# A change to a kernel

A Trainium2 kernel in raw Bass. Each change is traced through the code before it is run; then its result is given, and at the end why.

## The inputs

From the reference program:

~~~python
kernel_name = 'mk_adaln_ffn_d2_seqx_r4_f05c13'
~~~

The reference program's inputs, by name, type and shape:

~~~text
x: float32 [4, 512, 512]
fside_BxSxS_0: float32 [4, 512, 512]
cond_512: float32 [4, 128]
L0_cond_w: float32 [512]
L0_cond_u: float32 [512]
L0_ffn_gate_w: float32 [2048, 512]
L0_ffn_up_w: float32 [2048, 512]
L0_ffn_down_w: float32 [512, 2048]
L1_cond_w: float32 [512]
L1_cond_u: float32 [512]
L1_ffn_router_w: float32 [512, 8]
L1_ffn_Wa: float32 [8, 512, 128]
L1_ffn_Wb: float32 [8, 128, 512]
~~~

## The kernel

This version passes the check below. Parts that the changes do not touch are left out, as marked.

~~~python
import math
from contextlib import ExitStack
import numpy as np
import concourse.bass as bass
from concourse import mybir
FP32 = mybir.dt.float32
FP16 = mybir.dt.float16
FP8R = mybir.dt.float8e5
ALU = mybir.AluOpType
# ... lines 10 to 16 stand in the diff
    steps = [(u, n // 2 if n < 10 and n % 2 == 0 else None) for n, u in enumerate(weight_units(0))]
    return steps + [(("y", i), None) for i in range(4)]
def batch_steps(weights, following):
    steps, n = [], 0
# ... lines 21 to 34 stand in the diff
    KC = C // P
    NT = T // P
    I = gate_w.shape[0]
    NQ = I // 512
    NE, _, RANK = moe_a.shape
    BLK = 32
    NBLK = 512 // BLK
    assert (NT, KC, NQ, RANK) == (4, 4, 4, P)
    FP8_MAX = 448.0
    EPS = 1e-30
    E30 = float(np.exp(np.float32(30.0)))
    DOWN20 = 2.0 ** -20
    LEAST = 1.125 * 2.0 ** -6
    KY, KW, KH, KM = 8, 10, 10, 8
    PRO = first_steps()
    HEAD = batch_steps(True, True)
    MID = batch_steps(False, True)
    LAST = batch_steps(False, False)
    U_HEAD = len(PRO)
    U_MID = U_HEAD + len(HEAD)
    LM = len(MID)
    def units_before(b):
        return U_HEAD if isinstance(b, int) and b == 0 else (b - 1) * LM + U_MID
# ... lines 58 to 66 left out
    with ctx:
# ... lines 68 to 71 left out
        wg = sb("wg", [P, 2, NQ, KC, 512], FP16)
        wu = sb("wu", [P, 2, NQ, KC, 512], FP16)
        wd = sb("wd", [P, 2, NQ, 4, C], FP16)
# ... lines 75 to 79 left out
        ek = sb("ek", [P, 2, T])
# ... lines 81 to 87 left out
        yT = sb("yT", [P, 2, KC, T], FP16)
# ... lines 89 to 117 left out
        wa = parts_of(wg)[:, :, 0:KC * NE * RANK].rearrange("p a (k n) -> p a k n", k=KC)
        wb = parts_of(wu)[:, :, 0:NE * C].rearrange("p a (e n) -> p a e n", e=NE)
        def raw_at(w, part, at):
            return parts_of(w)[:, part, at:at + 2048].bitcast(FP32)
        wa_raw = [raw_at(w, part, 4096) for w in (wg, wu) for part in range(2)]
# ... lines 123 to 146 left out
        ps_gate, ps_up, ps_t, ps_m = bank("ps_gate"), bank("ps_up"), bank("ps_t"), bank("ps_m")
# ... lines 148 to 156 left out
        s_xnat = sem("s_xnat")
# ... lines 158 to 162 left out
        s_th = sem("s_th")
        s_ek = sem("s_ek")
        s_eu = sem("s_eu")
        s_cd = sem("s_cd")
        s_ln = sem("s_ln")
        s_rd = sem("s_rd")
        s_ytr = sem("s_ytr")
        s_ysrc = sem("s_ysrc")
        s_gate = sem("s_gate")
        s_up = sem("s_up")
        s_silu = sem("s_silu")
        s_h = sem("s_h")
# ... lines 175 to 186 left out
        s_lo = sem("s_lo")
# ... lines 188 to 206 left out
        s_e1 = sem("s_e1")
        s_m = sem("s_m")
        s_mhi = sem("s_mhi")
        s_mlo = sem("s_mlo")
        s_e2 = sem("s_e2")
        s_out = sem("s_out")
        s_outd = sem("s_outd")
        NCD = 15
        NRT = 16
        def part_of(unit, k, part):
            if unit[0] == "w":
                _, m, q, r = unit
                return (wg, wu, wd)[m][:, part, q, :, P * r:P * r + P]
            if unit[0] == "y":
# ... lines 221 to 226 stand in the diff
        def _(sp):
            def load_weight(u, unit):
                _, m, q, r = unit
                if u >= 4:
                    sp.wait_ge(s_qp, u - 3)
                rows = w_drams[m][P * (4 * q + r):P * (4 * q + r + 1), :] if m < 2 else \
                    w_drams[m][P * r:P * (r + 1), 512 * q:512 * (q + 1)]
                sp.dma_start(src[:, u % 4, :], rows).then_inc(s_wload[u % 4], 16)
            def load_cond(j, b, source):
                if not (isinstance(j, int) and j == 0):
                    sp.wait_ge(s_ftr, j * KC)
                    sp.wait_ge(s_xtr, j * KC)
                sp.dma_start(f_nat[:, :, :], f_t[b]).then_inc(s_fnat, 16)
                sp.dma_start(x_nat[:, :, :], source[b]).then_inc(s_xnat, 16)
            def load_residual(j, b, source, done, value):
                if done is not None:
                    sp.wait_ge(done, value)
# ... lines 244 to 246 left out
            for n, (w, u) in enumerate(((w0, u0), (w1, u1))):
# ... lines 248 to 252 left out
            units = [unit for unit, _ in PRO + HEAD]
            for u in range(4):
                load_weight(u, units[u])
            load_residual(0, 0, x_t, None, 0)
            for u in range(4, U_MID):
                if u == U_HEAD:
                    load_cond(1, 1, x_t)
                if units[u][0] == "w":
                    load_weight(u, units[u])
# ... lines 262 to 272 left out
            sp.wait_ge(s_up, 16 * NB - 4)
# ... lines 274 to 291 left out
        def _(pool):
# ... lines 293 to 297 left out
            nc.gpsimd.affine_select(out=ident[:, :], in_=ident[:, :], compare_op=ALU.not_equal, fill=1.0,
                                    base=0, pattern=[[-1, P]], channel_multiplier=1).then_inc(s_const, 1)
            nc.gpsimd.affine_select(out=onehot[:, :, :], in_=onehot[:, :, :], compare_op=ALU.not_equal, fill=1.0,
                                    base=0, pattern=[[-1, NE], [0, P]], channel_multiplier=1).then_inc(s_const, 1)
            nc.gpsimd.affine_select(out=lower[:, :, :], in_=lower[:, :, :], compare_op=ALU.is_gt, fill=0.0,
                                    base=0, pattern=[[1, NE], [-1, NE]], channel_multiplier=0).then_inc(s_const, 1)
# ... lines 304 to 307 left out
            def normalise(u, k, unit):
                pool.wait_ge(s_rinv, u + 1)
                if not (isinstance(u, int) and u < 4):
# ... lines 311 to 313 left out
            def dequantise(u, k):
                pool.wait_ge(s_nq, u + 1)
                at = blocks(qp[:, k % 4, :])
                nc.gpsimd.tensor_tensor(at, at, spread(scale[:, k % 4, :]), ALU.mult).then_inc(s_deq, 1)
            def cond_a(j):
                pool.wait_ge(s_eu, j + 1)
                if not isinstance(j, int):
                    nc.gpsimd.tensor_tensor(gap[:, 1:2], nleast[:, 0:1], nleast[:, 0:1], ALU.add)
                nc.gpsimd.tensor_scalar(eu[:, :], eu[:, :], E30, None, ALU.min).then_inc(s_pu, 1)
                pool.wait_ge(s_pu, j * 2 + 1)
                pool.wait_ge(s_cd, j * NCD + 1)
                nc.gpsimd.tensor_tensor(fT[:, :], eu[:, :], fT[:, :], ALU.mult).then_inc(s_pu, 1)
            def run(steps, base, k0, j0):
                for k, (unit, piece) in enumerate(steps):
# ... lines 328 to 335 stand in the diff
                run(MID, units_before(b), U_MID, b * KC + KC)
            uL = units_before(NB - 1)
            run(LAST, uL, U_MID, NB * KC)
            for n in range(16 - HALF, 16):
                dequantise(uL + n, U_MID + n)
            def low(b, e):
                pool.wait_ge(s_mhi, b * NE + (e + 1))
                nc.gpsimd.tensor_tensor(mT[:, e % 2, 1, :], ms[:, e % 2, :], mT[:, e % 2, 0, :], ALU.subtract)\
# ... lines 344 to 352 stand in the diff
            experts(NB - 1, False)
        @block.scalar
        def _(act):
            act.wait_ge(s_csum, 1)
            nc.scalar.activation(tf[:, :], csum[:, :], ACT.Sigmoid).then_inc(s_tf, 1)
            act.wait_ge(s_par, 5 * 16)
            nc.scalar.activation(ew[:, :, :], wv[:, :, :], ACT.Exp).then_inc(s_dw, 1)
            act.wait_ge(s_dw, 1)
            nc.scalar.activation(dw[:, :, :], ew[:, :, :], ACT.Exp, scale=-1.0).then_inc(s_dw, 1)
            def cond_x(j, c):
                act.wait_ge(s_ftr, j + 1)
# ... lines 364 to 369 stand in the diff
                act.wait_ge(s_fT, j + 1)
# ... lines 371 to 376 stand in the diff
                nc.scalar.activation(rd[:, :], rd[:, :], ACT.Exp, scale=-1.0).then_inc(s_rd, 1)
            def piece_of(layer, j0, c):
                if c < KC:
                    cond_x(j0 + c, c)
                if c > 0:
                    cond_ln(j0 + (c - 1), c - 1)
                if c < KC:
                    cond_e(layer, j0 + c, c)
            def high(u, k, unit, g0):
                act.wait_ge(s_tr, u + 1)
                if unit[0] == "h":
                    n = 4 * unit[1] + unit[2]
                    if not (isinstance(g0, int) and g0 + n < 2):
                        act.wait_ge(s_down, g0 + n - 1)
                nc.scalar.activation(part_of(unit, k, 0), ps_t[:, :].rearrange("p (k t) -> p k t", k=4), ACT.Copy,
                                     scale=-(2.0 ** power_of[unit[0]]))\
                    .then_inc(s_hi, 1)
            def carry(u):
                if not isinstance(u, int):
# ... lines 396 to 405 left out
            def own(u, k, unit, g0, y0):
                if unit[0] == "h":
                    n = 4 * unit[1] + unit[2]
                    act.wait_ge(s_gate, g0 + n + 1)
                    if not (isinstance(g0, int) and g0 + n < 2):
                        act.wait_ge(s_h, g0 + n - 1)
                    nc.scalar.activation(silu[:, n % 2, :], ps_gate[:, :], ACT.Silu, scale=2.0 ** -(KY + KW))\
                        .then_inc(s_silu, 1)
                if unit[0] == "y":
                    act.wait_ge(s_ytr, y0 + unit[1] + 1)
                    act.wait_ge(s_qp, u - 3)
                    nc.scalar.activation(src[:, k % 4, :], ps_m[:, :], ACT.Copy).then_inc(s_ysrc, 1)
            def run(steps, base, k0, before, g0, y0, j0, layer=0):
                units = before + [unit for unit, _ in steps]
# ... lines 420 to 434 stand in the diff
            def split_high(dst, raw, landed, part_free=None):
                act.wait_ge(landed, 16)
                nc.scalar.activation(dst, raw, ACT.Copy, scale=2.0 ** KM).then_inc(s_whi, 1)
            run(LAST, uL, U_MID, tail, gL, 4 * NB, 4 * NB, 1)
            high(uL + 13, U_MID + 13, ("h", 3, 1), gL)
            round_constant(uL + 15, U_MID + 15)
            def squares(b):
                act.wait_ge(s_cd, (b + NB + 1) * KC * NCD)
                nc.scalar.activation(sq[:, :, :], y_ch[:, :, :], ACT.Square).then_inc(s_sq, 1)
            def y_high(b):
                nc.scalar.activation(yT[:, 0, :, :], y_ch[:, :, :], ACT.Copy, scale=2.0 ** KM).then_inc(s_yhi, 1)
            def router(b):
                act.wait_ge(s_rt, b * NRT + 1)
# ... lines 448 to 452 left out
            def spread_copy(b, e):
                act.wait_ge(s_cb, b * NE + (e + 1))
                if e >= 2 or not (isinstance(b, int) and b == 0):
                    act.wait_ge(s_m, b * NE + (e - 1))
                nc.scalar.activation(cbs[:, e % 2, :], ps_t[:, :], ACT.Copy).then_inc(s_cbs, 1)
            def expert_high(b, e):
                act.wait_ge(s_m, b * NE + (e + 1))
                if e >= 2 or not (isinstance(b, int) and b == 0):
                    act.wait_ge(s_e2, b * NE + (e - 1))
                nc.scalar.activation(mT[:, e % 2, 0, :], ms[:, e % 2, :], ACT.Copy).then_inc(s_mhi, 1)
            def experts(b, following):
                spread_copy(b, 0)
                for e in range(NE):
                    if e + 1 < NE:
                        spread_copy(b, e + 1)
# ... lines 468 to 473 stand in the diff
                    act.wait_ge(s_e1, b * NE + NE)
                    y_high(b + 1)
                    router(b + 1)
            for k in range(KC):
                split_high(wa[:, 0, k, :], wa_raw[k], s_wa[k])
            high(uL + 14, U_MID + 14, ("h", 3, 2), gL)
            act.wait_ge(s_qp, uL + 16)
            squares(0)
            act.wait_ge(s_up, 16 * NB)
            y_high(0)
            high(uL + 15, U_MID + 15, ("h", 3, 3), gL)
            for k in range(4):
                split_high(wb[:, 0, 2 * k:2 * k + 2, :].rearrange("p e n -> p (e n)"), wb_raw[k], s_wb[k])
# ... lines 487 to 492 left out
        def _(dve):
            v = nc.vector
            n = [0]
            def link(ins):
                n[0] += 1
                ins.then_inc(s_prep, 1)
# ... lines 499 to 507 left out
            for layer in range(2):
                link(v.tensor_tensor(dec[:, layer], dw[:, layer].unsqueeze(2).to_broadcast([P, KC, NB]),
# ... lines 510 to 516 left out
            def cond_a(layer, j, c, b):
                at = j * NCD
                e = ek[:, c % 2, :]
                e_back = ek[:, c % 2, ::-1]
                dd = dec[:, layer, c, bass.ds(b, 1)].to_broadcast([P, T])
                g = gb[:, layer, c, bass.ds(b, 1)]
                k = kb[:, layer, c, bass.ds(b, 1)]
                def did(ins):
                    ins.then_inc(s_cd, 1)
                dve.wait_ge(s_ek, j + 1)
                did(v.scalar_tensor_tensor(out=ekv[:, :], in0=e, scalar=E30, in1=fT[:, :],
                                           op0=ALU.min, op1=ALU.mult))
                did(v.tensor_scalar(e, e, E30, None, ALU.min))
                dve.wait_ge(s_cd, at + 1)
                did(v.tensor_tensor_scan(fwd_n[:, :], dd, ekv[:, :], 0.0, ALU.mult, ALU.add))
                dve.wait_ge(s_cd, at + 2)
                did(v.tensor_tensor_scan(fwd_d[:, :], dd, e, 0.0, ALU.mult, ALU.add))
                dve.wait_ge(s_cd, at + 3)
                did(v.tensor_tensor(ini[:, 0:1], fwd_n[:, T - 1:T], g, ALU.mult))
                dve.wait_ge(s_cd, at + 4)
                did(v.tensor_tensor(ini[:, 1:2], fwd_d[:, T - 1:T], g, ALU.mult))
                dve.wait_ge(s_cd, at + 6)
                did(v.tensor_tensor_scan(e_back, dd, fwd_d[:, ::-1], ini[:, 1:2], ALU.mult, ALU.add))
                did(v.tensor_tensor_scan(ekv[:, ::-1], dd, fwd_n[:, ::-1], ini[:, 0:1], ALU.mult, ALU.add))
                dve.wait_ge(s_pu, j * 2 + 2)
                dve.wait_ge(s_cd, at + 7)
                did(v.scalar_tensor_tensor(out=fwd_d[:, :], in0=e, scalar=k, in1=eu[:, :],
                                           op0=ALU.mult, op1=ALU.add))
                dve.wait_ge(s_cd, at + 9)
# ... lines 546 to 558 stand in the diff
                v.scalar_tensor_tensor(out=fwd_d[:, :], in0=fwd_d[:, :], scalar=2.0, in1=rd[:, :],
                                       op0=ALU.subtract, op1=ALU.mult).then_inc(s_cd, 1)
                dve.wait_ge(s_cd, at + 14)
                if c == 0:
                    y_free()
                v.scalar_tensor_tensor(out=y_ch[:, c, :], in0=num[:, :], scalar=ncb[:, bass.ds(b, 1)],
                                       in1=fwd_d[:, :], op0=ALU.mult, op1=ALU.mult).then_inc(s_cd, 1)
            def piece_of(layer, j0, c, b, y_free):
                if c > 0:
                    cond_b(layer, j0 + (c - 1), c - 1, b, y_free)
                if c < KC:
                    cond_a(layer, j0 + c, c, b)
            def blocks(ap):
                return ap.rearrange("p (n k) -> p n k", k=BLK)
            def low(u, k, unit):
                dve.wait_ge(s_hi, u + 1)
                v.scalar_tensor_tensor(out=part_of(unit, k, 1), in0=ps_t[:, :].rearrange("p (k t) -> p k t", k=4),
                                       scalar=-(2.0 ** power_of[unit[0]]), in1=part_of(unit, k, 0),
                                       op0=ALU.mult, op1=ALU.subtract).then_inc(s_lo, 1)
# ... lines 578 to 587 left out
            def largest(u, k, unit, g0, y0, loads):
                if unit[0] == "h":
                    m = 4 * unit[1] + unit[2]
                    dve.wait_ge(s_silu, g0 + m + 1)
                    dve.wait_ge(s_up, g0 + m + 1)
                    v.scalar_tensor_tensor(out=src[:, k % 4, :], in0=ps_up[:, :], scalar=2.0 ** -(KY + KW),
                                           in1=silu[:, m % 2, :], op0=ALU.mult, op1=ALU.mult).then_inc(s_h, 1)
                    dve.wait_ge(s_h, g0 + m + 1)
                elif unit[0] == "y":
                    dve.wait_ge(s_ysrc, y0 + unit[1] + 1)
                else:
                    loads[k % 4] += 16
                    dve.wait_ge(s_wload[k % 4], loads[k % 4])
                v.tensor_reduce(amax[:, k % 2, :], blocks(src[:, k % 4, :]), AX.X, ALU.max,
                                apply_absolute_value=True).then_inc(s_amax, 1)
            def scales(u, k):
                dve.wait_ge(s_amax, u + 1)
                if not (isinstance(u, int) and u < 4):
# ... lines 606 to 617 left out
            def run(steps, base, k0, before, g0, y0, j0, b, loads, layer=0, y_free=None, sums=None):
                units = before + [unit for unit, _ in steps]
                nb = len(before)
                for k, (unit, piece) in enumerate(steps):
                    n, at = k0 + k, base + k
                    if n >= HALF:
                        round_up(at - HALF, n - HALF)
                    if unit[0] == "h":
                        low(at - BACK, n - BACK, units[nb + k - BACK])
                    else:
                        largest(at, n, unit, g0, y0, loads)
                    if n >= HALF:
                        round_off(at - HALF, n - HALF)
                    if unit[0] == "h":
                        largest(at, n, unit, g0, y0, loads)
                    scales(at, n)
# ... lines 634 to 648 stand in the diff
            uL, gL = units_before(NB - 1), 16 * (NB - 1)
            run(LAST, uL, U_MID, tail, gL, 4 * NB, 4 * NB, 0, loads, layer=1,
                y_free=lambda: dve.wait_ge(s_ytr, 4 * NB), sums=NB - 2)
            def split_low(dst, raw, high_, n):
                dve.wait_ge(s_whi, n)
                v.scalar_tensor_tensor(out=dst, in0=raw, scalar=2.0 ** KM, in1=high_,
                                       op0=ALU.mult, op1=ALU.subtract).then_inc(s_wlo, 1)
            def y_low(b):
                dve.wait_ge(s_yhi, b + 1)
                v.scalar_tensor_tensor(out=yT[:, 1, :, :].rearrange("p k t -> p (k t)"),
                                       in0=y_ch[:, :, :].rearrange("p k t -> p (k t)"), scalar=2.0 ** KM,
                                       in1=yT[:, 0, :, :].rearrange("p k t -> p (k t)"),
                                       op0=ALU.mult, op1=ALU.subtract).then_inc(s_ylo, 1)
            def router(b):
                at = b * NRT
                m = [0]
                def did(ins):
                    m[0] += 1
                    ins.then_inc(s_rt, 1)
                    dve.wait_ge(s_rt, at + m[0])
# ... lines 669 to 671 left out
                did(v.tensor_scalar(ssq[:, :], lgs[:, :, NE], 1e-24, None, ALU.max))
                dve.wait_ge(s_sqrt, b + 1)
                did(v.reciprocal(nr1[:, :], nrm[:, :]))
                did(v.tensor_tensor(nr1[:, :], nr1[:, :], ssq[:, :], ALU.mult))
                did(v.tensor_tensor(nr1[:, :], nr1[:, :], nrm[:, :], ALU.add))
                did(v.reciprocal(nr2[:, :], nr1[:, :]))
                did(v.scalar_tensor_tensor(out=lg[:, :, :], in0=lgs[:, :, 0:NE], scalar=2.0,
                                           in1=nr2[:, :].unsqueeze(2).to_broadcast(over_e),
                                           op0=ALU.mult, op1=ALU.mult))
                did(v.tensor_reduce(mx[:, :], lg[:, :, :], AX.X, ALU.max))
                did(v.tensor_tensor(lg[:, :, :], lg[:, :, :], mx[:, :].unsqueeze(2).to_broadcast(over_e),
                                    ALU.subtract))
                dve.wait_ge(s_exp, b + 1)
                did(v.tensor_reduce(zz[:, :], pe_[:, :, :], AX.X, ALU.add))
                did(v.reciprocal(mx[:, :], zz[:, :]))
                did(v.tensor_tensor(pe_[:, :, :], pe_[:, :, :], mx[:, :].unsqueeze(2).to_broadcast(over_e),
# ... lines 688 to 699 left out
                did(v.tensor_reduce(cnt[:, :, :], gt[:, :, :, :], AX.X, ALU.add))
                did(v.scalar_tensor_tensor(out=cmb[:, :, :], in0=cnt[:, :, :], scalar=1.5, in1=pe_[:, :, :],
                                           op0=ALU.is_lt, op1=ALU.mult))
                did(v.tensor_reduce(zz[:, :], cmb[:, :, :], AX.X, ALU.add))
                did(v.reciprocal(mx[:, :], zz[:, :]))
                did(v.tensor_tensor(cmb[:, :, :], cmb[:, :, :], mx[:, :].unsqueeze(2).to_broadcast(over_e),
                                    ALU.mult))
                assert m[0] == NRT
            ps_e = (ps_gate, ps_up)
            def expert(b, e):
                dve.wait_ge(s_e1, b * NE + (e + 1))
                dve.wait_ge(s_cbs, b * NE + (e + 1))
                if e >= 2 or not (isinstance(b, int) and b == 0):
                    dve.wait_ge(s_mlo, b * NE + (e - 1))
                v.scalar_tensor_tensor(out=ms[:, e % 2, :], in0=ps_e[e % 2][:, :], scalar=2.0 ** -KM,
                                       in1=cbs[:, e % 2, :], op0=ALU.mult, op1=ALU.mult).then_inc(s_m, 1)
            def finish(b):
                dve.wait_ge(s_xres, (b + NB) * 16 + 16)
                dve.wait_ge(s_e2, b * NE + NE)
                for i in range(NT):
                    v.scalar_tensor_tensor(out=x_res[:, i, :], in0=ps_o[i][:, :], scalar=2.0 ** -(2 * KM),
                                           in1=x_res[:, i, :], op0=ALU.mult, op1=ALU.add).then_inc(s_out, 1)
            def y_used(b):
                def wait():
                    dve.wait_ge(s_lgt, b + 1)
                    dve.wait_ge(s_ylo, b + 1)
                    dve.wait_ge(s_sq, b + 1)
                return wait
# ... lines 728 to 735 stand in the diff
                finish(b)
            low(uL + 13, U_MID + 13, ("h", 3, 1))
            for n in (14, 15):
                round_up(uL + n, U_MID + n)
                round_off(uL + n, U_MID + n)
            for k in range(KC):
                split_low(wa[:, 1, k, :], wa_raw[k], wa[:, 0, k, :], k + 1)
            low(uL + 14, U_MID + 14, ("h", 3, 2))
            y_low(0)
            low(uL + 15, U_MID + 15, ("h", 3, 3))
            for k in range(4):
                e2 = slice(2 * k, 2 * k + 2)
                split_low(wb[:, 1, e2, :].rearrange("p e n -> p (e n)"), wb_raw[k],
                          wb[:, 0, e2, :].rearrange("p e n -> p (e n)"), KC + k + 1)
# ... lines 750 to 754 left out
                experts(b, True)
            experts(NB - 1, False)
        @block.tensor
        def _(pe):
            t = nc.tensor
            pe.wait_ge(s_const, 7)
            def split_product(bank_, lhs, rhs, nk, first, last, done=None):
                for k in range(nk):
                    for n, (a, c) in enumerate(((0, 0), (0, 1), (1, 0))):
                        ins = t.matmul(bank_, lhs(a, k), rhs(c, k), start=first and k == 0 and n == 0,
                                       stop=last and k == nk - 1 and n == 2)
                if done is not None:
                    ins.then_inc(done, 1)
            def transpose4(bank_, tiles, done):
# ... lines 769 to 792 stand in the diff
                    pe.wait_ge(s_x1, (b - 1) * NT + (i + 1))
# ... lines 794 to 801 stand in the diff
                    pe.wait_ge(s_lo, u)
                transpose4(ps_t, [qp[:, k % 4, P * n:P * n + P] for n in range(4)], s_tr)
# ... lines 804 to 817 stand in the diff
                            pe.wait_ge(s_cd, (j0 + KC) * NCD)
                            pe.wait_ge(s_th, j0 + KC)
                        else:
                            pe.wait_ge(s_ysrc, y0 + i)
# ... lines 822 to 857 stand in the diff
            ps_e = (ps_gate, ps_up)
            def router(b):
                pe.wait_ge(s_rwl, 16)
                pe.wait_ge(s_sq, b + 1)
                if isinstance(b, int) and b == 0:
                    pe.wait_ge(s_lo, uL + 16)
                else:
                    pe.wait_ge(s_cbs, b * NE)
                for i in range(NT):
                    for k in range(KC):
                        t.matmul(ps_t[:, 16 * i:16 * i + NE], y_ch[:, k, P * i:P * i + P], rw[:, k, :],
                                 start=k == 0, stop=k == KC - 1)
                    for k in range(KC):
                        ins = t.matmul(ps_t[:, 16 * i + NE:16 * i + NE + 2], sq[:, k, P * i:P * i + P], ones[:, :],
                                       start=k == 0, stop=k == KC - 1)
                ins.then_inc(s_lgt, 1)
            def combine(b):
                pe.wait_ge(s_rt, b * NRT + NRT)
                for i in range(NT):
                    ins = t.transpose(ps_t[0:NE, P * i:P * i + P], cmb[:, i, :], ident[:, :])
                ins.then_inc(s_ctr, 1)
# ... lines 879 to 884 left out
            def first(b, e):
                if e < 2 and isinstance(b, int) and b == 0:
                    pe.wait_ge(s_silu if e == 0 else s_h, 16 * NB)
                else:
                    pe.wait_ge(s_m, b * NE + (e - 1))
                split_product(ps_e[e % 2][:, :], lambda a, k: wa[:, a, k, RANK * e:RANK * e + RANK],
                              lambda c, k: yT[:, c, k, :], KC, True, True, s_e1)
            def second(b, e):
                pe.wait_ge(s_mlo, b * NE + (e + 1))
                for i in range(NT):
                    if e == 0:
                        if isinstance(b, int) and b == 0:
                            pe.wait_ge(s_x1, NB * NT)
                        else:
                            pe.wait_ge(s_out, (b - 1) * NT + (i + 1))
                    for n, (a, c) in enumerate(((0, 0), (0, 1), (1, 0))):
                        ins = t.matmul(ps_o[i][:, :], mT[:, e % 2, a, P * i:P * i + P], wb[:, c, e, :],
                                       start=e == 0 and n == 0, stop=e == NE - 1 and n == 2)
                ins.then_inc(s_e2, 1)
            def batch(b, following):
                pe.wait_ge(s_ylo, b + 1)
                first(b, 0)
                combine(b)
                spread(b, 0)
                for e in range(NE):
                    if e + 1 < NE:
# ... lines 911 to 917 stand in the diff
            router(0)
            down(uL + 14, 3, 2, NB - 1)
            down(uL + 15, 3, 3, NB - 1)
            pe.wait_ge(s_wlo, 8)
            batch(0, True)
            with pe.Fori(1, NB - 1) as b:
                batch(b, True)
            batch(NB - 1, False)
_INS = ['x', 'fside_BxSxS_0', 'cond_512', 'L0_cond_w', 'L0_cond_u', 'L0_ffn_gate_w', 'L0_ffn_up_w', 'L0_ffn_down_w',
        'L1_cond_w', 'L1_cond_u', 'L1_ffn_router_w', 'L1_ffn_Wa', 'L1_ffn_Wb']
def kernel(**inputs):
    import numpy as _np
    import concourse.bacc as _bacc
# ... lines 931 to 934 left out
    for name in _INS:
        a = _np.ascontiguousarray(inputs[name])
        arrays[f"in_{name}_dram"] = a
        args.append(nc.dram_tensor(f"in_{name}_dram", a.shape, _mybir.dt.from_np(a.dtype), kind="ExternalInput").ap())
    shape = inputs["x"].shape
    args.append(nc.dram_tensor("out_0_dram", shape, _mybir.dt.float32, kind="ExternalOutput").ap())
# ... lines 941 to 943 left out
~~~

## The check

Each version is built for the chip and then run in the instruction-level simulator with its race detector on. The run must end, and the outputs must be finite and agree with the reference within bounds. A version can fail by a data race, a semaphore race, a deadlock, NaN or inf, wrong values, a read of memory that it has not written, or a refusal by the build. The simulator fills memory that was never written with NaN and refuses most reads of bytes that still belong to an earlier tile.

## Change 1, to the kernel above

~~~diff
--- before.py
+++ after.py
@@ -10,7 +10,8 @@
 ACT = mybir.ActivationFunctionType
 AX = mybir.AxisListType
 HALF, BACK = 2, 3
-Y_AT = (7, 3, 2, 1)
+PIECES = {0: 0, 3: 1, 6: 2, 9: 3, 11: 4}
+Y_AT = (7, 5, 3, 1)
 def weight_units(q):
     return [("w", m, q, r) for m in range(3) for r in range(4)]
 def first_steps():
@@ -21,14 +22,20 @@
     for q in range(4):
         more = weight_units(q + 1) if weights and q < 3 else []
         for i in range(4):
-            steps.append((("h", q, i), n // 3 if n % 3 == 0 and n < 15 else None))
+            steps.append((("h", q, i), PIECES.get(n)))
             steps += [(u, None) for u in more[3 * i:3 * i + 3]]
-            if following and q == 3 and i == 0:
-                steps.append((("y", 0), None))
+            if following and q == 3:
+                steps.append((("y", i), None))
             n += 1
-    if following:
-        steps += [(("y", i), None) for i in range(1, 4)]
     return steps
+def products(steps):
+    plan = {k: [] for k in range(len(steps))}
+    at = [k for k, (unit, _) in enumerate(steps) if unit[0] == "h"]
+    nexts = at[1:] + ([len(steps)] if steps[-1][0][0] == "y" else [])
+    for n, k in enumerate(nexts):
+        plan[max(at[n], k - 2) if at else k - 1].append(("gate", n + 1 if at else 16))
+        plan[k - 1].append(("up", n + 1 if at else 16))
+    return plan
 def adaln_ffn(nc, x, f, cond, w0, u0, gate_w, up_w, down_w, w1, u1, router_w, moe_a, moe_b, out):
     NB, T, C = x.shape
     P = 128
@@ -221,6 +228,7 @@
                 return yT[:, part, :, P * unit[1]:P * unit[1] + P]
             n = 4 * unit[1] + unit[2]
             return hT[:, n % 2, part, :, :]
+        tail = [("y", 2), ("h", 3, 3), ("y", 3)]
         power_of = {"w": KW, "y": KY, "h": KH}
         block = ctx.enter_context(nc.Block())
         @block.sync
@@ -328,8 +336,8 @@
                     if k0 + k >= HALF:
                         dequantise(base + (k - HALF), k0 + k - HALF)
                     normalise(base + k, k0 + k, unit)
-                    if piece is not None and piece < KC:
-                        cond_a(j0 + piece)
+                    if k > 0 and steps[k - 1][1] in range(KC):
+                        cond_a(j0 + steps[k - 1][1])
             run(PRO, 0, 0, 0)
             run(HEAD, U_HEAD, U_HEAD, KC)
             with pool.Fori(1, NB - 1) as b:
@@ -344,9 +352,9 @@
                     .then_inc(s_mlo, 1)
             def experts(b, following):
                 for e in range(NE):
-                    if following and e < KC:
-                        cond_a((b + (NB + 1)) * KC + e)
                     low(b, e)
+                    if following and 1 <= e <= KC:
+                        cond_a((b + (NB + 1)) * KC + (e - 1))
             experts(0, True)
             with pool.Fori(1, NB - 1) as b:
                 experts(b, True)
@@ -364,6 +372,7 @@
                 if not (isinstance(j, int) and j == 0):
                     act.wait_ge(s_cd, (j - 1) * NCD + 11)
                 nc.scalar.activation(fT[:, :], ps_m[:, :], ACT.Copy).then_inc(s_fT, 1)
+            def cond_tanh(j, c):
                 act.wait_ge(s_xtr, j + 1)
                 nc.scalar.activation(th[:, c % 2, :], ps_m[:, :], ACT.Tanh, scale=0.5).then_inc(s_th, 1)
             def cond_e(layer, j, c):
@@ -371,6 +380,7 @@
                 nc.scalar.activation(ek[:, c % 2, :], fT[:, :], ACT.Exp).then_inc(s_ek, 1)
                 nc.scalar.activation(eu[:, :], fT[:, :], ACT.Exp, bias=uv[:, layer, c:c + 1]).then_inc(s_eu, 1)
             def cond_ln(j, c):
+                nc.scalar.preload_act_table_set("natural_log_exp_and_others")
                 act.wait_ge(s_cd, j * NCD + 10)
                 nc.scalar.activation(rd[:, :], ek[:, c % 2, :], ACT.Ln).then_inc(s_ln, 1)
                 act.wait_ge(s_ln, j + 1)
@@ -420,15 +430,16 @@
                 nb = len(before)
                 for k, (unit, piece) in enumerate(steps):
                     if k0 + k >= BACK:
-                        high(base + (k - BACK), k0 + k - BACK, units[nb + k - BACK], g0)
+                        high(base + (k - BACK), k0 + k - BACK, units[nb + k - BACK], g0 if k >= BACK else g0 - 16)
                     if k0 + k >= 1:
                         round_constant(base + (k - 1), k0 + k - 1)
                     own(base + k, k0 + k, unit, g0, y0)
+                    if k > 0 and steps[k - 1][1] in range(KC):
+                        cond_tanh(j0 + steps[k - 1][1], steps[k - 1][1])
                     if piece is not None:
                         piece_of(layer, j0, piece)
-            tail = [("y", 1), ("y", 2), ("y", 3)]
             run(PRO, 0, 0, [], 0, 0, 0)
-            run(HEAD, U_HEAD, U_HEAD, tail, 0, 4, 4)
+            run(HEAD, U_HEAD, U_HEAD, [("y", 1), ("y", 2), ("y", 3)], 0, 4, 4)
             with act.Fori(1, NB - 1) as b:
                 run(MID, units_before(b), U_MID, tail, b * 16, b * 4 + 4, b * 4 + 4)
             uL, gL = units_before(NB - 1), 16 * (NB - 1)
@@ -468,6 +479,8 @@
                     if following and e == NE - 1:
                         squares(b + 1)
                     expert_high(b, e)
+                    if following and 1 <= e <= KC:
+                        cond_tanh((b + (NB + 1)) * KC + (e - 1), e - 1)
                     if following and e <= KC:
                         piece_of(1, (b + (NB + 1)) * KC, e)
                 if following:
@@ -546,13 +559,15 @@
                 did(v.tensor_scalar(e, fwd_d[:, :], 1e-8, None, ALU.max))
                 did(v.scalar_tensor_tensor(out=num[:, :], in0=ekv[:, :], scalar=k, in1=fT[:, :],
                                            op0=ALU.mult, op1=ALU.add))
+            def cond_b(layer, j, c, b, y_free):
+                at = j * NCD
+                e = ek[:, c % 2, :]
+                def did(ins):
+                    ins.then_inc(s_cd, 1)
                 dve.wait_ge(s_th, j + 1)
                 dve.wait_ge(s_cd, at + 11)
                 did(v.scalar_tensor_tensor(out=num[:, :], in0=th[:, c % 2, :], scalar=1.0, in1=num[:, :],
                                            op0=ALU.add, op1=ALU.mult))
-            def cond_b(layer, j, c, b, y_free):
-                at = j * NCD
-                e = ek[:, c % 2, :]
                 dve.wait_ge(s_rd, j + 1)
                 v.tensor_tensor(fwd_d[:, :], e, rd[:, :], ALU.mult).then_inc(s_cd, 1)
                 dve.wait_ge(s_cd, at + 13)
@@ -634,15 +649,14 @@
                     if unit[0] != "h" and n >= BACK:
                         low(at - BACK, n - BACK, units[nb + k - BACK])
                     inverses(at, n)
-                    if sums is not None and k == 1:
+                    if sums is not None and k == 2:
                         for i in range(NT):
                             sum_x1(sums, i)
-                    if piece is not None:
-                        piece_of(layer, j0, piece, b, y_free)
-            tail = [("y", 1), ("y", 2), ("y", 3)]
+                    if k > 0 and steps[k - 1][1] is not None:
+                        piece_of(layer, j0, steps[k - 1][1], b, y_free)
             loads = [0] * 4
             run(PRO, 0, 0, [], 0, 0, 0, 0, loads, y_free=lambda: None)
-            run(HEAD, U_HEAD, U_HEAD, tail, 0, 4, 4, 1, loads, y_free=lambda: dve.wait_ge(s_ytr, 4))
+            run(HEAD, U_HEAD, U_HEAD, [("y", 1), ("y", 2), ("y", 3)], 0, 4, 4, 1, loads, y_free=lambda: dve.wait_ge(s_ytr, 4))
             with dve.Fori(1, NB - 1) as b:
                 run(MID, units_before(b), U_MID, tail, b * 16, b * 4 + 4, b * 4 + 4, b + 1, loads,
                     y_free=lambda: dve.wait_ge(s_ytr, b * 4 + 4), sums=b - 1)
@@ -728,8 +742,8 @@
             def experts(b, following):
                 for e in range(NE):
                     expert(b, e)
-                    if following and e <= KC:
-                        piece_of(1, (b + (NB + 1)) * KC, e, b + 1, y_used(b))
+                    if following and 1 <= e <= KC + 1:
+                        piece_of(1, (b + (NB + 1)) * KC, e - 1, b + 1, y_used(b))
                 if following:
                     y_low(b + 1)
                     router(b + 1)
@@ -769,24 +783,23 @@
                 for i, tile in enumerate(tiles):
                     ins = t.transpose(bank_[:, P * i:P * i + P], tile, ident[:, :])
                 ins.then_inc(done, 1)
-            def cond_a(j, c, bank_free):
+            def cond_f(j, c, bank_free):
                 if c == 0:
                     pe.wait_ge(s_fnat, (j // KC) * 16 + 16 if isinstance(j, int) else j * 4 + 16)
-                    pe.wait_ge(s_xnat, (j // KC) * 16 + 16 if isinstance(j, int) else j * 4 + 16)
                 bank_free(j)
                 transpose4(ps_m, [f_nat[:, i, P * c:P * c + P] for i in range(NT)], s_ftr)
+            def cond_x(j, c):
+                if c == 0:
+                    pe.wait_ge(s_xnat, ((j // KC) * 16 + 16) if isinstance(j, int) else j * 4 + 16)
                 pe.wait_ge(s_fT, j + 1)
                 transpose4(ps_m, [x_nat[:, i, P * c:P * c + P] for i in range(NT)], s_xtr)
-            def gate_up(g, q, i):
-                lhs = lambda a, k: yT[:, a, k, P * i:P * i + P]
+            def product(what, g, n):
+                q, i = n // 4 % 4, n % 4
+                w, bank_, read, done = (wg, ps_gate, s_silu, s_gate) if what == "gate" else (wu, ps_up, s_h, s_up)
                 if not (isinstance(g, int) and g == 0):
-                    pe.wait_ge(s_silu, g)
-                split_product(ps_gate[:, :], lhs, lambda c, k: wg[:, c, q, k, :], KC, True, True,
-                              s_gate)
-                if not (isinstance(g, int) and g == 0):
-                    pe.wait_ge(s_h, g)
-                split_product(ps_up[:, :], lhs, lambda c, k: wu[:, c, q, k, :], KC, True, True,
-                              s_up)
+                    pe.wait_ge(read, g)
+                split_product(bank_[:, :], lambda a, k: yT[:, a, k, P * i:P * i + P],
+                              lambda c, k: w[:, c, q, k, :], KC, True, True, done)
             def down(u, q, i, b):
                 pe.wait_ge(s_lo, u + 1)
                 if q == 0 and not (isinstance(b, int) and b == 0):
@@ -794,8 +807,6 @@
                 n = (4 * q + i) % 2
                 split_product(ps_o[i][:, :], lambda a, k: hT[:, n, a, k, :], lambda c, k: wd[:, c, q, k, :],
                               4, q == 0, q == NQ - 1, s_down)
-            def ready_y(base, i):
-                return base - Y_AT[i] + 1
             def parts(u, k):
                 pe.wait_ge(s_deq, u + 1)
                 if not (isinstance(u, int) and u == 0):
@@ -804,14 +815,8 @@
             def run(steps, base, k0, before, g0, y0, j0, b, ready):
                 units = before + [unit for unit, _ in steps]
                 nb = len(before)
+                plan = products(steps)
                 for k, (unit, piece) in enumerate(steps):
-                    if unit[0] == "h":
-                        _, q, i = unit
-                        if b is not None and isinstance(b, int) and b == 0:
-                            pe.wait_ge(s_lo, ready[unit])
-                        elif q == 0:
-                            pe.wait_ge(s_lo, ready_y(base, i))
-                        gate_up(g0 + (4 * q + i), q, i)
                     if unit[0] == "y":
                         i = unit[1]
                         if i == 0:
@@ -822,36 +827,41 @@
                         transpose4(ps_m, [y_ch[:, c, P * i:P * i + P] for c in range(KC)], s_ytr)
                     if k0 + k >= HALF:
                         parts(base + (k - HALF), k0 + k - HALF)
-                    if k0 + k >= BACK:
-                        past = units[nb + k - BACK]
-                        if past[0] == "h":
-                            down(base + (k - BACK), past[1], past[2], b)
+                    for what, n in plan[k]:
+                        if what == "gate":
+                            if n in ready:
+                                pe.wait_ge(s_lo, base + ready[n])
+                            product(what, g0 + n, n)
                     if piece is not None and piece < KC:
                         def free(j, c=piece):
                             if c > 0:
                                 pe.wait_ge(s_th, j)
                             elif not (isinstance(y0, int) and y0 == 0):
                                 pe.wait_ge(s_ysrc, y0)
-                        cond_a(j0 + piece, piece, free)
-            order = {unit: n for n, (unit, _) in enumerate(PRO + HEAD) if unit[0] == "w"}
-            ready = {}
-            for unit, _ in HEAD:
-                if unit[0] == "h":
-                    _, q, i = unit
-                    need = max(order[("w", m, q, r)] for m in range(2) for r in range(4)) + 1
-                    ready[unit] = max(need, ready_y(U_HEAD, i) if i else U_HEAD - 3)
-            order_d = {q: max(order[("w", 2, q, r)] for r in range(4)) + 1 for q in range(NQ)}
-            for n, (unit, _) in enumerate(HEAD):
-                if unit[0] == "h":
-                    assert order_d[unit[1]] <= U_HEAD + n + 1
-                    assert ready[unit] <= U_HEAD + n - (BACK - 1)
-            tail = [("y", 1), ("y", 2), ("y", 3)]
-            run(PRO, 0, 0, [], 0, 0, 0, 0, None)
-            run(HEAD, U_HEAD, U_HEAD, tail, 0, 4, 4, 0, ready)
+                        cond_f(j0 + piece, piece, free)
+                    if k > 0 and steps[k - 1][1] in range(KC):
+                        cond_x(j0 + steps[k - 1][1], steps[k - 1][1])
+                    if k0 + k >= BACK:
+                        past = units[nb + k - BACK]
+                        if past[0] == "h":
+                            down(base + (k - BACK), past[1], past[2], b if k >= BACK else b - 1)
+                    for what, n in plan[k]:
+                        if what == "up":
+                            product(what, g0 + n, n)
+            places = {unit: n for n, (unit, _) in enumerate(HEAD)}
+            ready_pro = {16: U_HEAD - 3}
+            ready_head = {i: i - 3 for i in range(1, 4)}
+            for q in range(1, NQ):
+                ready_head[4 * q] = max(places["w", m, q, r] for m in range(2) for r in range(4)) + 1
+            ready_head[16] = len(HEAD) - Y_AT[0] + 1
+            ready_mid = {i: 1 - Y_AT[i] for i in range(1, 4)}
+            ready_mid[16] = LM - Y_AT[0] + 1
+            run(PRO, 0, 0, [], -16, 0, 0, 0, ready_pro)
+            run(HEAD, U_HEAD, U_HEAD, [("y", 1), ("y", 2), ("y", 3)], 0, 4, 4, 0, ready_head)
             with pe.Fori(1, NB - 1) as b:
-                run(MID, units_before(b), U_MID, tail, b * 16, b * 4 + 4, b * 4 + 4, b, None)
+                run(MID, units_before(b), U_MID, tail, b * 16, b * 4 + 4, b * 4 + 4, b, ready_mid)
             uL, gL = units_before(NB - 1), 16 * (NB - 1)
-            run(LAST, uL, U_MID, tail, gL, 4 * NB, 4 * NB, NB - 1, None)
+            run(LAST, uL, U_MID, tail, gL, 4 * NB, 4 * NB, NB - 1, ready_mid)
             parts(uL + 14, U_MID + 14)
             down(uL + 13, 3, 1, NB - 1)
             parts(uL + 15, U_MID + 15)
@@ -911,7 +921,9 @@
                         first(b, e + 1)
                         spread(b, e + 1)
                     if following and e < KC:
-                        cond_a((b + (NB + 1)) * KC + e, e, lambda j: pe.wait_ge(s_th, j))
+                        cond_f((b + (NB + 1)) * KC + e, e, lambda j: pe.wait_ge(s_th, j))
+                    if following and 1 <= e <= KC:
+                        cond_x((b + (NB + 1)) * KC + (e - 1), e - 1)
                     if following and e == NE - 1:
                         router(b + 1)
                     second(b, e)
~~~

### Trace

1. Hunks in order.
 - Constants: `PIECES` and `Y_AT` (7,5,3,1).
 - `batch_steps`: y units interleave with h(3,i). `products` plans gate and up.
 - `tail` becomes y2, h33, y3.
 - Pool: `cond_a` runs one step later in `run`, and in experts after `low` with e-1.
 - ACT: `cond_x` splits off `cond_tanh` (ps_m, th, s_xtr, s_th). `cond_ln` gains a table preload. `high` uses `g0 - 16` for k < BACK. Experts gain `cond_tanh` for e-1.
 - DVE: the s_cd operation number 12 moves from `cond_a` to `cond_b`. Pieces come one step later. Sums move to k == 2.
 - PE: `cond_a` splits into `cond_f` (f_nat, ps_m, s_ftr) and `cond_x` (x_nat, ps_m, s_xtr). `gate_up` becomes `product` (ps_gate, ps_up, s_silu, s_h). `ready` offsets are new. Experts call `cond_f` and then `cond_x`.

2. Unit numbering. PRO has 16 steps and U_HEAD = 16. HEAD has 16 h, 36 w and 4 y, 56 in all, so U_MID = 72. MID has h0 to h12 at 0 to 12, then y0 13, h13 14, y1 15, h14 16, y2 17, h15 18, y3 19. Thus LM = 20, and LM minus the positions of the y units gives 7, 5, 3, 1, agreeing with `Y_AT`. The last three units of HEAD and MID are y2, h33, y3 as `tail` says, while HEAD itself is given y1, y2, y3 from PRO.

3. `products`. PRO: `at` is empty, so gate 16 and up 16 land in plan[15]. With g0 = -16 this is g = 0, which skips the read wait, and q = 16//4%4 = 0, i = 0. MID: gate 1 and up 1 are in plan[0]; gate 13 in plan[12], up 13 in plan[13]; gate 16 in plan[18], up 16 in plan[19]. LAST ends with an h and so makes 1 to 15. Each product is emitted once.

4. Do the `ready` values cover yT? PRO: 13 is y0 at u = 12. HEAD n = 1: 16 - 2 = 14 is y1 at u = 13. HEAD n = 4: gate and up weights for q = 1 end at place 10, so s_lo >= 27. HEAD n = 16: 16 + 50 = 66, y0 at u = 65. MID n = 1, 2, 3: base - 4, base - 2, base, matching y1 (base - 5), y2 (base - 3), y3 (base - 1). MID n = 16: base + 14 for y0 at base + 13. All agree.

5. Can a new y overwrite a yT slice still in use? ACT `high` of y0 waits `s_tr`, whose transposes are PE step 15. Up 12, the last reader of slice 0, is at PE step 11. y1: step 17 against up 13 at step 13. y3: step 1 of the next run against up 15 at step 17. The Trainium skill's page on TensorE states that matmuls start and complete in program order, so these are ordered.

6. Does the MID seam hang? PE step 0: `parts(base-2)` needs low(base-3), which DVE does in its step 0. Gate 1 needs s_silu of g0 + 1, which ACT `own` gives in step 0 from gate 16 of the previous run. Up 1 needs s_h, which DVE `largest` gives in step 0 from up 16. `high` of h33 in step 1 asks s_down of g0 - 16 + 14, the count after down 13; correct. Down of h33 is at PE step 1, sums at DVE step 2, and down h00 at PE step 3 waits `s_x1`. No cycle appears. The body of `sum_x1` is left out.

7. s_cd counting. `cond_a` now makes 11 increments, and `cond_b` makes 12 to 15. `piece_of` calls `cond_b` of j-1 before `cond_a` of j, so the sequence of counts is unchanged. `num` is written at 11 and updated at 12 after `dve.wait_ge(s_cd, at + 11)`. th[c%2] is rewritten by `cond_tanh(j)` after `cond_x(j)` on ACT, which waited `(j - 1) * NCD + 11`, beyond every read of j-2. Ordered.

8. ps_m inside `run`. `cond_f` of piece c is at step k, and `cond_x` of the same piece at step k + 1, after s_fT. The next `cond_f` waits `s_th` of j. PRO pieces are at 0, 2, 4, 6, so `cond_x` at 1, 3, 5, 7 always precedes the next `cond_f`. In MID the pieces are at 0, 3, 6, 9. The wait can be met, because the needed `cond_x` was issued at an earlier step. The last `cond_x` at step 10 precedes y0 at 13.

9. The experts have no such step between. PE, in iteration e, runs:
 `cond_f((b + (NB + 1)) * KC + e, e, lambda j: pe.wait_ge(s_th, j))`
 and afterwards
 `cond_x((b + (NB + 1)) * KC + (e - 1), e - 1)`.
 Is the order of these two safe? Put J = (NB+1)*KC, b = 0. The runs before made tanh for j = 0 to J-1 (NB batches of layer 0 and LAST with j0 = 4*NB), so s_th = J. At e = 0, `cond_f(J)` waits s_th >= J and passes. `cond_x` is not called since e < 1.

10. At e = 1, `cond_f(J+1)` calls `bank_free(j)`, that is `pe.wait_ge(s_th, J + 1)`. The increment that takes s_th from J to J + 1 is `cond_tanh(J)` on ACT, the only writer of s_th. That instruction waits `act.wait_ge(s_xtr, j + 1)` = J + 1. s_xtr is raised by `transpose4(... s_xtr)` in `cond_x(J)`, which PE issues only after the blocked `cond_f(J+1)`. The wait stands in the PE stream itself, so nothing behind it can be issued.

11. Could anything release it? s_xtr has no other increment in the printed code; before this point it stands at J. ACT at e = 1 calls `cond_tanh(J)` after `expert_high` and blocks there. DVE `cond_b(J)` also needs s_th, but it lies downstream. No timing changes this: it is a cycle PE, s_th, ACT, s_xtr, PE. It needs NE >= 2 and `following`, and `batch(0, True)` is issued unconditionally; NE is at least 8, since wb is split as four pairs of experts.

12. Remaining places. Pool `cond_a` at e-1 after `low` and DVE pieces at e-1 are shifted consistently with each other. `preload_act_table_set("natural_log_exp_and_others")` names a set that the Trainium skill lists as holding exp and ln; whether the builder accepts the call cannot be seen, and it changes no data.

13. Weighing. The products, ready counts and s_cd split close. The expert loop holds a certain cycle on every schedule: at b = 0, e = 1 PE waits for tanh of J while the transposes that tanh reads are behind that wait. No race or wrong read was found before it. The forecast is a deadlock.

Verdict before the run: it deadlocks (chance of passing: 3 in 100).

### Result

The version deadlocked.

~~~text
DeadlockException: Deadlock detected!
simulate(): machine quiescent with 16 timeline(s) still parked — deadlock:
  Core 0: ACT waits for PE, PE waits for ACT.
  The program has branches, so an instruction said to be still to come may never run.
  Core 0: ACT is stuck at I-2461 (Activation, kernel.py:377): s_xtr (Sem115) is 20 and must be >= 21. PE I-8861 (Matmult, kernel.py:784) would add 1, but comes 8 instructions after I-8852, where PE is stuck; 7 more instructions would add to it.
  Core 0: PE is stuck at I-8852 (Matmult, kernel.py:784): s_th (Sem117) is 20 and must be >= 21. ACT I-2461 (Activation, kernel.py:377) would add 1, but ACT is stuck at it; 7 more instructions would add to it.
  Core 0: DVE is stuck at I-5207 (EventS
~~~

## Trying a fix

Steps 9 to 11 found it: PE's stuck wait, s_th 20 needing 21, is `cond_f(J+1)` with J = 20; ACT's, s_xtr 20 needing 21, is `cond_tanh(J)`. The repair must issue `cond_x(J)` before that wait. In `run`, pieces lie at least two steps apart.

~~~diff
--- before.py
+++ after.py
@@ -921,8 +921,8 @@
                         first(b, e + 1)
                         spread(b, e + 1)
+                    if following and 1 <= e <= KC:
+                        cond_x((b + (NB + 1)) * KC + (e - 1), e - 1)
                     if following and e < KC:
                         cond_f((b + (NB + 1)) * KC + e, e, lambda j: pe.wait_ge(s_th, j))
-                    if following and 1 <= e <= KC:
-                        cond_x((b + (NB + 1)) * KC + (e - 1), e - 1)
                     if following and e == NE - 1:
                         router(b + 1)
~~~

`cond_x(e - 1)` waits only for the `fT` copy that ACT issued one iteration earlier, so its transposes let `cond_tanh` raise s_th, and `cond_f(e)` then passes. ACT reaches that tanh after `expert_high(e)`, which needs no later PE work. `ps_m` stays ordered through s_fT and s_th, and all counts are unchanged. The risk is a fault later in the expert loops, which the first run never reached. Chance of passing: 88 in 100.

The patched version passed the check.

The pass confirms that the swap breaks the cycle and that the expert loops end without another fault; the patched version was not run on a chip. It cures the fault and keeps the split, with `cond_x` still one iteration after its `cond_f`. The forecast's "waits only for the `fT` copy" is false at e = 1: `if c == 0:` adds a wait for s_xnat, which the load of x satisfies.

## Why change 1 failed

The deciding rule comes from the code: a wait in an in-order queue must not stand ahead of the instruction that leads to its own release. The Trainium skill's TensorE page lets only LDWEIGHTS move ahead, while matmuls stay in program order, and its hang page names unsatisfiable semaphore waits. In the passing kernel `cond_a` issued both groups of transposes of one piece together, ahead of the next piece's wait. A chip would likely hang too; not run.

The trace in hindsight. Steps 9 to 11 decided the case, and they hold. Recounted: U_MID 72, LM 20, the `ready` values 13, 14, 27 and 66, and the 11 plus 4 increments of s_cd. The doubt in step 12 about the table preload is settled as far as the builder goes, since the program reached the simulator, and the patched version passed with the call in place. Step 6 left the body of `sum_x1` unseen, and NE at least 8 in step 11 is inferred from the four pairs of `wb`.

To carry over. When a change splits one helper into two calls that are interleaved across loop trips, check on the in-order queue that the half which feeds another engine's signal is issued before the next trip's wait for that signal, and check every loop where the pair is called, since here `run` was ordered safely and the expert loop was not.
